# Moving the layer-norm statistics tail of the pipelined RWKV stage from the Vector engine to ScalarE and GpSimd, and reordering the ScalarE period

A Trainium2 kernel in raw Bass, reviewed for correctness before it was run.

## The reference

~~~python
import numpy as np
import jax
import jax.numpy as jnp
def _softmax(x, axis=-1):
    return jax.nn.softmax(x, axis=axis)
def _gelu(x):
    return jax.nn.gelu(x, approximate=True)
def _silu(x):
    return jax.nn.silu(x)
def _sigmoid(x):
    return jax.nn.sigmoid(x)
def _layernorm(x, axis=-1, eps=1e-05):
    m = jnp.mean(x, axis=axis, keepdims=True)
    v = jnp.var(x, axis=axis, keepdims=True)
    return (x - m) / jnp.sqrt(v + eps)
def _scatter_add(tgt, idx, src, axis=0):
    return tgt.at[idx].add(src)
def _segment_sum(src, seg, n):
    return jax.ops.segment_sum(src, seg, n)
kernel_name = 'mk_seq_postln_d1_jaxref_r4_17ef04'
def setup_inputs(seed: int=0):
    np.random.seed(seed)
    _w = jnp.asarray
    def _L0_attn_setup():
        import jax, jax.numpy as jnp
        import numpy as np
        from jax import lax
        SHIFT = 1
        GAMMA = 0.25
        def q_shift_1d(x, shift=SHIFT, gamma=GAMMA):
            B, T, C = x.shape
            c1 = int(C * gamma)
            c2 = int(C * gamma * 2)
            fwd = jnp.pad(x[:, :T - shift, :c1], ((0, 0), (shift, 0), (0, 0)))
            bwd = jnp.pad(x[:, shift:, c1:c2], ((0, 0), (0, shift), (0, 0)))
            return jnp.concatenate([fwd, bwd, x[:, :, c2:]], axis=-1)
        def wkv_scan(w, u, k, v):
            B, T, C = k.shape
            ew = jnp.exp(w)
            def step(carry, kv):
                a, b = carry
                kt, vt = kv
                eku = jnp.exp(u + kt)
                out = (a + eku * vt) / (b + eku)
                ek = jnp.exp(kt)
                return ((a * ew + ek * vt, b * ew + ek), out)
            k_t = jnp.moveaxis(k, 1, 0)
            v_t = jnp.moveaxis(v, 1, 0)
            init = (jnp.zeros((B, C), k.dtype), jnp.zeros((B, C), k.dtype))
            _, ys = lax.scan(step, init, (k_t, v_t))
            return jnp.moveaxis(ys, 0, 1)
        key = jax.random.key(seed)
        ks = jax.random.split(key, 10)
        B, T, C = (8, 1024, 256)
        s = 1.0 / np.sqrt(C)
        return {'x': jax.random.normal(ks[0], (B, T, C), jnp.float32), 'Wk': jax.random.normal(ks[1], (C, C), jnp.float32) * s, 'Wv': jax.random.normal(ks[2], (C, C), jnp.float32) * s, 'Wr': jax.random.normal(ks[3], (C, C), jnp.float32) * s, 'Wo': jax.random.normal(ks[4], (C, C), jnp.float32) * s, 'spatial_decay': jax.random.normal(ks[5], (C,), jnp.float32), 'spatial_first': jax.random.normal(ks[6], (C,), jnp.float32), 'mix_k': jax.random.uniform(ks[7], (C,), jnp.float32), 'mix_v': jax.random.uniform(ks[8], (C,), jnp.float32), 'mix_r': jax.random.uniform(ks[9], (C,), jnp.float32)}
    _L0_attn_in = _L0_attn_setup()
    def _L0_ffn_setup():
        import jax, jax.numpy as jnp
        import numpy as np
        B, S, D, H, F = (4, 1024, 256, 16, 1024)
        CAP = 0.125
        ROPE_BASE = 10000.0
        def rmsnorm(x, g):
            return x * jax.lax.rsqrt(jnp.mean(x * x, -1, keepdims=True) + 1e-06) * g
        def rope(t, pos):
            hd = t.shape[-1]
            inv = 1.0 / ROPE_BASE ** (jnp.arange(0, hd, 2, dtype=jnp.float32) / hd)
            f = pos[:, None, :, None].astype(jnp.float32) * inv
            emb = jnp.concatenate([f, f], axis=-1)
            cos, sin = (jnp.cos(emb), jnp.sin(emb))
            rot = jnp.concatenate([-t[..., hd // 2:], t[..., :hd // 2]], axis=-1)
            return t * cos + rot * sin
        key = jax.random.key(seed)
        ks = jax.random.split(key, 9)
        scale = 0.02
        x = jax.random.normal(ks[0], (B, S, D), jnp.float32)
        causal = jnp.where(jnp.tril(jnp.ones((S, S), bool)), 0.0, -1000000000.0).astype(jnp.float32)
        attention_mask = jnp.broadcast_to(causal[None, None], (B, 1, S, S))
        position_ids = jnp.broadcast_to(jnp.arange(S, dtype=jnp.int32), (B, S))
        return {'x': x, 'attention_mask': attention_mask, 'position_ids': position_ids, 'router_w': jax.random.normal(ks[1], (D, 1), jnp.float32) * scale, 'router_b': jnp.zeros((1,), jnp.float32), 'wq': jax.random.normal(ks[2], (D, D), jnp.float32) * scale, 'wk': jax.random.normal(ks[3], (D, D), jnp.float32) * scale, 'wv': jax.random.normal(ks[4], (D, D), jnp.float32) * scale, 'wo': jax.random.normal(ks[5], (D, D), jnp.float32) * scale, 'w1': jax.random.normal(ks[6], (D, F), jnp.float32) * scale, 'w2': jax.random.normal(ks[7], (F, D), jnp.float32) * scale, 'ln1': jnp.ones((D,), jnp.float32), 'ln2': jnp.ones((D,), jnp.float32)}
    _L0_ffn_in = _L0_ffn_setup()
    _d = {'L0_attn_x': _L0_attn_in['x'], 'L0_attn_Wk': _L0_attn_in['Wk'], 'L0_attn_Wv': _L0_attn_in['Wv'], 'L0_attn_Wr': _L0_attn_in['Wr'], 'L0_attn_Wo': _L0_attn_in['Wo'], 'L0_attn_spatial_decay': _L0_attn_in['spatial_decay'], 'L0_attn_spatial_first': _L0_attn_in['spatial_first'], 'L0_attn_mix_k': _L0_attn_in['mix_k'], 'L0_attn_mix_v': _L0_attn_in['mix_v'], 'L0_attn_mix_r': _L0_attn_in['mix_r'], 'L0_ffn_attention_mask': _L0_ffn_in['attention_mask'], 'L0_ffn_position_ids': _L0_ffn_in['position_ids'], 'L0_ffn_router_w': _L0_ffn_in['router_w'], 'L0_ffn_router_b': _L0_ffn_in['router_b'], 'L0_ffn_wq': _L0_ffn_in['wq'], 'L0_ffn_wk': _L0_ffn_in['wk'], 'L0_ffn_wv': _L0_ffn_in['wv'], 'L0_ffn_wo': _L0_ffn_in['wo'], 'L0_ffn_w1': _L0_ffn_in['w1'], 'L0_ffn_w2': _L0_ffn_in['w2'], 'L0_ffn_ln1': _L0_ffn_in['ln1'], 'L0_ffn_ln2': _L0_ffn_in['ln2']}
    _x0 = _d['L0_attn_x']
    _d['L0_attn_x'] = jax.random.normal(jax.random.fold_in(jax.random.key(seed), 1), (32, 512, 256), dtype=_x0.dtype)
    del _x0
    return _d
def reference(L0_attn_x, L0_attn_Wk, L0_attn_Wv, L0_attn_Wr, L0_attn_Wo, L0_attn_spatial_decay, L0_attn_spatial_first, L0_attn_mix_k, L0_attn_mix_v, L0_attn_mix_r, L0_ffn_attention_mask, L0_ffn_position_ids, L0_ffn_router_w, L0_ffn_router_b, L0_ffn_wq, L0_ffn_wk, L0_ffn_wv, L0_ffn_wo, L0_ffn_w1, L0_ffn_w2, L0_ffn_ln1, L0_ffn_ln2):
    def _L0_attn_ref(x, Wk, Wv, Wr, Wo, spatial_decay, spatial_first, mix_k, mix_v, mix_r):
        import jax, jax.numpy as jnp
        import numpy as np
        from jax import lax
        SHIFT = 1
        GAMMA = 0.25
        def q_shift_1d(x, shift=SHIFT, gamma=GAMMA):
            B, T, C = x.shape
            c1 = int(C * gamma)
            c2 = int(C * gamma * 2)
            fwd = jnp.pad(x[:, :T - shift, :c1], ((0, 0), (shift, 0), (0, 0)))
            bwd = jnp.pad(x[:, shift:, c1:c2], ((0, 0), (0, shift), (0, 0)))
            return jnp.concatenate([fwd, bwd, x[:, :, c2:]], axis=-1)
        def wkv_scan(w, u, k, v):
            B, T, C = k.shape
            ew = jnp.exp(w)
            def step(carry, kv):
                a, b = carry
                kt, vt = kv
                eku = jnp.exp(u + kt)
                out = (a + eku * vt) / (b + eku)
                ek = jnp.exp(kt)
                return ((a * ew + ek * vt, b * ew + ek), out)
            k_t = jnp.moveaxis(k, 1, 0)
            v_t = jnp.moveaxis(v, 1, 0)
            init = (jnp.zeros((B, C), k.dtype), jnp.zeros((B, C), k.dtype))
            _, ys = lax.scan(step, init, (k_t, v_t))
            return jnp.moveaxis(ys, 0, 1)
        B, T, C = x.shape
        xx = q_shift_1d(x)
        xk = x * mix_k + xx * (1.0 - mix_k)
        xv = x * mix_v + xx * (1.0 - mix_v)
        xr = x * mix_r + xx * (1.0 - mix_r)
        k = jnp.einsum('btc,oc->bto', xk, Wk)
        v = jnp.einsum('btc,oc->bto', xv, Wv)
        r = jnp.einsum('btc,oc->bto', xr, Wr)
        sr = jax.nn.sigmoid(r)
        wkv_out = wkv_scan(spatial_decay / T, spatial_first / T, k, v)
        return jnp.einsum('btc,oc->bto', sr * wkv_out, Wo)
    def _L0_ffn_ref(x, attention_mask, position_ids, router_w, router_b, wq, wk, wv, wo, w1, w2, ln1, ln2):
        import jax, jax.numpy as jnp
        import numpy as np
        B, S, D, H, F = (4, 1024, 256, 16, 1024)
        CAP = 0.125
        ROPE_BASE = 10000.0
        def rmsnorm(x, g):
            return x * jax.lax.rsqrt(jnp.mean(x * x, -1, keepdims=True) + 1e-06) * g
        def rope(t, pos):
            hd = t.shape[-1]
            inv = 1.0 / ROPE_BASE ** (jnp.arange(0, hd, 2, dtype=jnp.float32) / hd)
            f = pos[:, None, :, None].astype(jnp.float32) * inv
            emb = jnp.concatenate([f, f], axis=-1)
            cos, sin = (jnp.cos(emb), jnp.sin(emb))
            rot = jnp.concatenate([-t[..., hd // 2:], t[..., :hd // 2]], axis=-1)
            return t * cos + rot * sin
        b, s, d = x.shape
        hd = d // H
        weights = (x @ router_w)[..., 0] + router_b[0]
        k = int(CAP * s)
        topv, topi = jax.lax.top_k(weights, k)
        thr = topv[:, -1]
        sel_mask = (weights > thr[:, None]).astype(x.dtype)
        kc = k - 1
        sel_idx = jnp.sort(topi[:, :kc], axis=1)
        bidx = jnp.arange(b)[:, None]
        x_sel = x[bidx, sel_idx]
        pos_sel = position_ids[bidx, sel_idx]
        w_sel = weights[bidx, sel_idx]
        m = attention_mask[:, 0]
        m_sel = m[bidx[:, :, None], sel_idx[:, :, None], sel_idx[:, None, :]]
        hn = rmsnorm(x_sel, ln1)
        def heads(t):
            return t.reshape(b, kc, H, hd).transpose(0, 2, 1, 3)
        q = rope(heads(hn @ wq), pos_sel)
        kk = rope(heads(hn @ wk), pos_sel)
        v = heads(hn @ wv)
        sc = jnp.einsum('bhqd,bhkd->bhqk', q, kk) / np.sqrt(hd).astype(np.float32)
        sc = sc + m_sel[:, None]
        a = jax.nn.softmax(sc, axis=-1)
        o = jnp.einsum('bhqk,bhkd->bhqd', a, v).transpose(0, 2, 1, 3).reshape(b, kc, d) @ wo
        x1 = x_sel + o
        x2 = x1 + jax.nn.gelu(rmsnorm(x1, ln2) @ w1) @ w2
        proc = x2 * w_sel[..., None]
        out = jnp.zeros_like(x).at[bidx, sel_idx].set(proc)
        return out + x * (1.0 - sel_mask)[..., None]
    x = L0_attn_x
    x = _layernorm(x + _L0_attn_ref(x, L0_attn_Wk, L0_attn_Wv, L0_attn_Wr, L0_attn_Wo, L0_attn_spatial_decay, L0_attn_spatial_first, L0_attn_mix_k, L0_attn_mix_v, L0_attn_mix_r), axis=-1)
    x = _layernorm(x + _L0_ffn_ref(x, L0_ffn_attention_mask, L0_ffn_position_ids, L0_ffn_router_w, L0_ffn_router_b, L0_ffn_wq, L0_ffn_wk, L0_ffn_wv, L0_ffn_wo, L0_ffn_w1, L0_ffn_w2, L0_ffn_ln1, L0_ffn_ln2), axis=-1)
    return x
_drawn_inputs = setup_inputs
def setup_inputs(seed=0):
    import zlib
    import numpy as np
    out = dict(_drawn_inputs(seed))
    spreads = {'L0_ffn_ln1': (1.0, 0.6), 'L0_ffn_ln2': (1.0, 0.6)}
    factors = {'L0_attn_spatial_decay': 8.0,
     'L0_attn_spatial_first': 64.0,
     'L0_attn_mix_k': 2.955,
     'L0_attn_mix_r': 4.559,
     'L0_ffn_router_w': 4.003,
     'L0_ffn_wq': 8.0,
     'L0_ffn_wk': 8.0,
     'L0_ffn_wv': 8.0,
     'L0_ffn_wo': 8.0,
     'L0_ffn_w1': 4.089,
     'L0_ffn_w2': 4.006}
    for name, (base, spread) in spreads.items():
        noise = np.random.default_rng([zlib.crc32(name.encode()), seed]).standard_normal(out[name].shape)
        drawn = base * np.exp(spread * noise) if base else spread * noise
        out[name] = jnp.asarray(drawn.astype(out[name].dtype))
    for name, factor in factors.items():
        out[name] = (out[name] * factor).astype(out[name].dtype)
    return out
~~~

## The kernel before

This version passed the check below.

Parts that the change does not touch are left out, as marked.

~~~python
import concourse.bass as bass
from concourse import mybir
from contextlib import ExitStack
import numpy as np
def rwkv_then_selected_block_kernel(nc, x_chan, w_attn, columns, mask_rows, positions,
                                    router_w, router_b, w_qk, w_v, w_o, w_up, w_down,
                                    out):
    fp32 = mybir.dt.float32
    i32 = mybir.dt.int32
    u32 = mybir.dt.uint32
    ALU = mybir.AluOpType
    ACT = mybir.ActivationFunctionType
    AX = mybir.AxisListType
    P = 128
    B, C, T = x_chan.shape
    CC = C // P
    TJ = T // P
    HALF = C // 4
    EPS = 1e-5
    RING = 4
    DEN_EXP = 32
    LN2 = 0.6931471805599453
    K = T // 8
    KC = K - 1
    NP = B // 2
    H, HD = 16, 16
    F = w_up.shape[1]
    FC = F // P
    GP = 2
    NG = NP // GP
    NA = 9
    SA = 2 * NA
    S = 1024
    MB = positions.shape[1] // TJ
    TWO_PI_INV = 0.15915494309189535
    C1, C2, C3 = 6.28125, 0.0019340515136718750, 1.2556659146474e-06
    PI = 3.1415925
    HALF_PI = 1.5707963267948966
    MAGIC = 12582912.0
    NEG = -3.0e38
    ctx = ExitStack()
    with ctx:
        def sb(name, shape, dt=fp32):
            return ctx.enter_context(nc.sbuf_tensor(name, shape, dt))
        def sem(name):
            return ctx.enter_context(nc.semaphore(name))
# ... lines 47 to 62 left out
        lnbias = sb("lnbias", [P, 2])
        MEAN, VAR, DOT, VE, VN, S1, S2 = range(7)
        stats_all = sb("stats_all", [P, B, TJ, 7])
        weights = sb("weights", [P, TJ, B])
        meansq = sb("meansq", [P, B, TJ])
# ... lines 68 to 70 left out
        ARENA = 27520
# ... lines 72 to 88 left out
        st6 = both(TJ, 6)
        stat = both(TJ, 7)
        nm = both(TJ)
        xc = [place(CC, T) for _ in range(RING)]
        xm = both(3, T)
# ... lines 94 to 101 left out
        LAST = 5 * T
# ... lines 103 to 107 left out
        NT = MB * TJ * HD // 2
# ... lines 109 to 111 left out
        ps = ctx.enter_context(nc.psum_tensor("ps", [P, 8, 512], fp32))
        f32r = mybir.dt.float32r
        OHS = NP * TJ * P
# ... lines 115 to 185 left out
        VB = RING * H * 34
# ... lines 187 to 233 left out
        bn_done = sem("bn_done")
        aggr_done = sem("aggr_done")
        t2_done = sem("t2_done")
        s2_done = sem("s2_done")
        nm_done = sem("nm_done")
        rows_done = sem("rows_done")
        values_picked = sem("values_picked")
# ... lines 241 to 243 left out
        dve_chain = sem("dve_chain")
        stats_kept = sem("stats_kept")
        meansq_ready = sem("meansq_ready")
        rms_ln = sem("rms_ln")
# ... lines 248 to 331 left out
        DEPTH = 4
        LOOPED = 5
# ... lines 334 to 342 left out
        PICK = 16
# ... lines 344 to 347 left out
        class At:
# ... lines 349 to 352 left out
            def back(self, d):
                return At(self.i, self.k - d, self.ring)
            def exists(self):
                return not isinstance(self.n, int) or 0 <= self.n < B
            def below(self, count):
# ... lines 358 to 366 left out
        def _(sp):
# ... lines 368 to 383 left out
            def period(at):
                if at.back(-2).exists():
                    load_channels(at.back(-2))
                if at.had(4) and at.back(4).exists():
                    store_rows(at.back(4))
            sp.dma_start(ptok[:, :], positions).then_inc(pos_in, 16)
# ... lines 390 to 403 left out
            sp.dma_start(w_stage.rearrange("p (c o) -> p c o", o=C), w_down.rearrange("(c p) o -> p c o", p=P)).then_inc(w_staged, 16)
        @block.gpsimd
        def _(pool):
            g = nc.gpsimd
            g.memset(ident[:, :], 0.0).then_inc(ident_made, 1)
            pool.wait_ge(ident_made, 1)
            g.affine_select(out=ident[:, :], in_=ident[:, :], compare_op=ALU.not_equal, fill=1.0,
                            base=0, pattern=[[-1, P]], channel_multiplier=1).then_inc(ident_made, 1)
            g.memset(mhalf[:, :], -0.5).then_inc(consts_made, 1)
            g.memset(zero_col[:, :], 0.0).then_inc(consts_made, 1)
            g.memset(ones[:, :], 1.0).then_inc(ones_made, 1)
            g.memset(lnbias[:, 0:1], -DEN_EXP * LN2).then_inc(consts_made, 1)
            g.memset(lnbias[:, 1:2], 1e-6).then_inc(consts_made, 1)
            g.iota(pcol_i[:, :], pattern=[[0, 1]], base=0, channel_multiplier=1).then_inc(iotas_made, 1)
            g.iota(seq_i[:, :], pattern=[[2, NP]], base=0, channel_multiplier=0).then_inc(iotas_made, 1)
            g.iota(slot_i[:, :], pattern=[[1, K]], base=1, channel_multiplier=0).then_inc(iotas_made, 1)
            for d in range(HD // 2):
                g.memset(inv[:, d:d + 1], float(1.0 / np.float32(10000.0) ** np.float32(2.0 * d / HD))).then_inc(inv_made, 1)
            g.memset(blk[:, :], 0.25).then_inc(blk_made, 1)
            pool.wait_ge(blk_made, 1)
            g.affine_select(out=blk[:, :], in_=blk[:, :], compare_op=ALU.is_ge, fill=0.0, base=0,
                            pattern=[[-HD, P // HD]], channel_multiplier=1).then_inc(blk_made, 1)
            pool.wait_ge(blk_made, 2)
            g.affine_select(out=blk[:, :], in_=blk[:, :], compare_op=ALU.is_ge, fill=0.0, base=HD - 1,
                            pattern=[[HD, P // HD]], channel_multiplier=-1).then_inc(blk_made, 1)
            pool.wait_ge(consts_made, 4)
            pool.wait_ge(small_in, 3 * 16)
            def differences_of(s):
                pool.wait_ge(chan_in[s.k], 48 * (s.i + 1))
                pool.wait_ge(scaled, s.n)
                g.tensor_tensor(diff[:, :], xc[s.k][:, 0, :], xs[s.k][:, :], ALU.subtract).then_inc(diff_made, 1)
            def mixes_of(s):
                pool.wait_ge(scaled, s.n + 1)
                for m in range(3):
                    last = g.tensor_tensor(xm[s.par][:, m, :], xm[s.par][:, m, :], xs[s.k][:, :], ALU.add)
                last.then_inc(mixed, 1)
            def log_sum_of(s):
                pool.wait_ge(ld_done, s.n + 1)
                pool.wait_ge(ls_done, s.n + 1)
                g.tensor_tensor(ld[s.par][:, :, :], ld[s.par][:, :, :], er[s.par][:, :, :], ALU.add).then_inc(sum_done, 1)
            def gate_of(s):
                pool.wait_ge(num_done, s.n + 1)
                pool.wait_ge(rec_done, s.n + 1)
                if s.had(2):
                    pool.wait_ge(y_ready, s.n - 1)
                g.tensor_tensor(gg[s.par][:, :, :], num[s.par][:, :, :], ld[s.par][:, :, :], ALU.mult).then_inc(g_ready, 1)
            def scale_of(s):
                pool.wait_ge(t2_done, s.n + 1)
                if s.had(2):
                    pool.wait_ge(rows_done, s.n - 1)
                g.tensor_tensor(stat[s.par][:, :, S1:S2 + 1], stat[s.par][:, :, VE:VN + 1], mhalf[:, 0:2 * TJ].rearrange("p (j a) -> p j a", a=2), ALU.pow).then_inc(s2_done, 1)
            pool.wait_ge(mixed, 1)
            def gather_rows(q, batch):
                pool.wait_ge(idx_ready, batch)
                for k in range(RING):
                    pool.wait_ge(row_out[k], 16 * len(range(k, SA if q < NA else B, RING)))
                g.indirect_dma_start(xsel(q), None, out_rows[0:SA * T, :] if q < NA else out_rows,
                                     bass.IndirectOffsetOnAxis(ap=row_i[:, q:q + 1], axis=0)).then_inc(rows_in[q % 8], 16)
            def gather_mask(q):
                if q >= 3:
                    pool.wait_ge(mt_turned, q - 2)
                g.indirect_dma_start(mrow[q % 3], None, mask_rows,
                                     bass.IndirectOffsetOnAxis(ap=msk_i[:, q:q + 1], axis=0)).then_inc(mrow_in[q % 3], 16)
            def normed(q):
                pool.wait_ge(rows_in[q % 8], 16 * (q // 8 + 1))
                if q >= 2:
                    pool.wait_ge(hn_turned, q - 1)
                g.tensor_scalar(hn[q % 2], xsel(q), slotval[:, q, 2:3], None, ALU.mult).then_inc(hn_made, 1)
            def x_of(q):
                pool.wait_ge(hn_made, q + 1)
                g.tensor_scalar(xsel(q), xsel(q), slotval[:, q, 0:1], None, ALU.mult).then_inc(x_made, 1)
            def rope_end(q):
                pool.wait_ge(rope_part, q + 1)
                dst = rq[q % 2].rearrange("p (h a d) -> p h a d", a=2, d=HD // 2)
                tmp = rtmp.rearrange("p (h a d) -> p h a d", a=2, d=HD // 2)
                for half, op in ((0, ALU.subtract), (1, ALU.add)):
                    last = g.tensor_tensor(dst[:, :, half, :], dst[:, :, half, :], tmp[:, :, half, :], op)
                last.then_inc(rope_done, 1)
            def normed2(q):
                pool.wait_ge(rstd2_done, q + 1)
                if q >= 2:
                    pool.wait_ge(hn2_turned, q - 1)
                g.tensor_scalar(hn2[q % 2], x1[:, q, :], norm2[q % 2][:, 2:3], None, ALU.mult).then_inc(hn2_made, 1)
            def value_tiles_cleared():
                pool.wait_ge(mixed, B)
                for k in range(RING):
                    g.memset(vblk[k], 0.0).then_inc(zeros_made, 1)
                pool.wait_ge(zeros_made, RING)
                pool.wait_ge(which_half, 1)
                for k in range(RING):
                    g.tensor_copy(vblk[k].rearrange("p b (n d) -> p (b n) d", d=34)[:, :, 32:34], hind[:, :].unsqueeze(1).to_broadcast([P, H, 2])).then_inc(zeros_made, 1)
            def split_weight(n):
                hi, lo = ((wup_hi, wup_lo), (wdn_hi, wdn_lo))[n // 4]
                part = slice(512 * (n % 4), 512 * (n % 4 + 1))
                pool.wait_ge(w_rounded, n // 2 + 1)
                g.tensor_tensor(lo.rearrange("p c o -> p (c o)")[:, part], w_stage[:, part], hi.rearrange("p c o -> p (c o)")[:, part].bitcast(fp32),
                                ALU.subtract).then_inc(w_split, 1)
            def period(at):
                nxt = at.back(-1)
                if nxt.exists():
                    differences_of(nxt)
                if at.had(1) and at.back(1).exists():
                    gate_of(at.back(1))
                if nxt.exists():
                    mixes_of(nxt)
                if at.had(3) and at.back(3).exists():
                    scale_of(at.back(3))
                if at.exists():
                    log_sum_of(at)
                if not isinstance(at.n, int):
# ... lines 514 to 557 left out
            def store_group(n):
                pool.wait_ge(outr_ready, n + 1)
                for q in range(GP * n, GP * (n + 1)):
                    g.indirect_dma_start(out_rows, bass.IndirectOffsetOnAxis(ap=row_i[:, q:q + 1], axis=0),
                                         outr[:, q, :], None).then_inc(scattered, 16)
            for group in range(NG):
                pool.wait_ge(x2_var_ready, group + 1)
# ... lines 565 to 570 left out
        def _(pe):
# ... lines 572 to 575 left out
            def projections(s):
                pe.wait_ge(mixed, s.n + 1)
                for m, bank, ready, used in ((0, psK, k_ready, den_done), (1, psV, v_ready, num_done), (2, psR, r_ready, clamp_done)):
                    if s.had(1):
                        pe.wait_ge(used, s.n)
                    if m == 2 and isinstance(s.n, int):
                        selection_read(s.n)
                    for o in range(CC):
# ... lines 584 to 598 left out
            def period(at):
                if at.exists():
                    projections(at)
                if at.had(1) and at.back(1).exists():
                    outputs(at.back(1))
                if isinstance(at.n, int):
# ... lines 605 to 803 left out
            def up(g):
                pe.wait_ge(h2_split, g.n + 1)
                for k in range(FC // 2):
                    if g.had(1):
                        pe.wait_ge(gelu_done, FC // 2 * (g.n - 1) + k + 1)
                    for h in range(2):
                        chunk = slice((2 * k + h) * P, (2 * k + h + 1) * P)
                        for c in range(CC):
                            for t, (w, x) in enumerate(((wup_hi, h2_hi), (wup_hi, h2_lo), (wup_lo, h2_hi))):
                                last = mm(ps[:, k, h * GP * P:(h + 1) * GP * P], w[:, c, chunk], x[g.par][:, c, :],
                                          start=(c == 0 and t == 0), stop=(c == CC - 1 and t == 2))
                    last.then_inc(up_ready, 1)
            def down(g):
# ... lines 817 to 819 left out
                for i in range(GP):
                    for f in range(FC):
                        for t, (x, w) in enumerate(((u_hi, wdn_hi), (u_hi, wdn_lo), (u_lo, wdn_hi))):
                            last = mm(ps[:, 4 + g.par, i * C:(i + 1) * C], x[:, f, i * P:(i + 1) * P], w[:, f, :],
                                      start=(f == 0 and t == 0), stop=(f == FC - 1 and t == 2))
                last.then_inc(down_ready, 1)
            def mlp_period(g):
                if g.back(-1).below(NG):
                    up(g.back(-1))
                down(g)
            pe.wait_ge(w_split, 8)
            up(At(0, 0, 2))
            by_twos(pe, NG, mlp_period)
        @block.scalar
        def _(act):
            a = nc.scalar
            act.wait_ge(ang_ready, 1)
            a.activation(trt, trn, ACT.Sin).then_inc(sin_done, 1)
            a.preload_act_table_set("natural_log_exp_and_others")
            act.wait_ge(small_in, 3 * 16)
            a.activation(euw[:, :, :], uw, ACT.Exp, scale=1.0 / T).then_inc(eu_made, 1)
            act.wait_ge(consts_made, 4)
            def exp_k_of(s):
                act.wait_ge(k_ready, s.n + 1)
                if s.had(1):
                    act.wait_ge(ekv_done, s.n)
                a.activation(ek[:, :, :], psK[:, :, :], ACT.Exp).then_inc(ek_done, 1)
                a.activation(psK[:, :, :], psK[:, :, :], ACT.Exp).then_inc(ekp_done, 1)
            def exp_r_of(s):
                act.wait_ge(r_ready, s.n + 1)
                a.activation(psR[:, :, :], psR[:, :, :], ACT.Exp, scale=-1.0).then_inc(er_done, 1)
            def ln_den_of(s):
                act.wait_ge(den_done, s.n + 1)
                if s.had(2):
                    act.wait_ge(g_ready, s.n - 1)
                a.activation(ld[s.par][:, :, :], den[s.par][:, :, :], ACT.Ln, scale=2.0 ** -DEN_EXP).then_inc(ld_done, 1)
            def ln_gate_of(s):
                act.wait_ge(clamp_done, s.n + 1)
                a.activation(er[s.par][:, :, :], er[s.par][:, :, :], ACT.Ln, bias=1.0).then_inc(ls_done, 1)
            def reciprocal_of(s):
                act.wait_ge(sum_done, s.n + 1)
                a.activation(ld[s.par][:, :, :], ld[s.par][:, :, :], ACT.Exp, scale=-1.0, bias=lnbias[:, 0:1]).then_inc(rec_done, 1)
            def differences_scaled(s):
                act.wait_ge(diff_made, s.n + 1)
                if s.had(2):
                    act.wait_ge(r_ready, s.n - 1)
                for m in range(3):
                    last = a.activation(xm[s.par][:, m, :], diff[:, :], ACT.Copy, scale=mix[:, m:m + 1])
                last.then_inc(scaled, 1)
            def evacuation_of(s):
                act.wait_ge(y_ready, s.n + 1)
                if s.had(RING):
                    act.wait_ge(row_out[s.k], 16 * s.i)
                a.activation(xt[s.k][:, :, :], psY[:, :, :], ACT.Copy).then_inc(y_read, 1)
            def rows_of(s):
                act.wait_ge(nm_done, s.n + 1)
                for j in range(TJ):
                    last = a.activation(xt[s.k][:, j, :], xt[s.k][:, j, :], ACT.Identity,
                                        scale=stat[s.par][:, j, S2:S2 + 1], bias=nm[s.par][:, j:j + 1])
                last.then_inc(rows_done, 1)
            def rms_of(s0, s1):
                act.wait_ge(meansq_ready, 1 if s0 == 0 else 2)
                a.activation(meansq[:, s0:s1, :], meansq[:, s0:s1, :], ACT.Ln, bias=lnbias[:, 1:2]).then_inc(rms_ln, 1)
                act.wait_ge(rms_ln, 1 if s0 == 0 else 2)
                a.activation(meansq[:, s0:s1, :], meansq[:, s0:s1, :], ACT.Exp, scale=-0.5).then_inc(rms_done, 1)
            def period(at):
                if at.had(1) and at.back(1).exists():
                    reciprocal_of(at.back(1))
                if at.exists():
                    exp_k_of(at)
                if at.back(-1).exists():
                    differences_scaled(at.back(-1))
                if at.exists():
                    exp_r_of(at)
                    ln_den_of(at)
                if at.had(4) and at.back(4).exists():
                    rows_of(at.back(4))
                if at.exists():
                    ln_gate_of(at)
                if at.had(1) and at.back(1).exists():
                    evacuation_of(at.back(1))
                if isinstance(at.n, int) and at.n == 22:
                    rms_of(0, SA)
            periods(act, period)
            last_periods(period, past=B + 2)
            def hnT_copy(at):
                act.wait_ge(hn_turned, at.n + 1)
                if at.had(2):
                    act.wait_ge(v_projected, at.n - 1)
                for c in range(CC):
                    last = a.activation(hnT[at.par][:, c, :], ps[:, 5, c * P:(c + 1) * P], ACT.Copy, scale=gains[:, 0, c:c + 1])
                last.then_inc(hnT_done, 1)
            def v_copy(at):
                act.wait_ge(v_projected, at.n + 1)
                if at.had(RING):
                    act.wait_ge(pv_ready, at.n - RING + 1)
                for b in range(2):
                    for h in range(2):
                        dst = vblk[at.k][h * K:(h + 1) * K, b, :].rearrange("p (n d) -> p n d", d=34)[:, :, h * HD:(h + 1) * HD]
                        src = ps[b * K:(b + 1) * K, 4, 0:C].rearrange("p (n d) -> p n d", d=2 * HD)[:, :, h * HD:(h + 1) * HD]
                        last = a.activation(dst, src, ACT.Copy)
                last.then_inc(vblk_done, 1)
            def exp_p(at):
                act.wait_ge(sub_done, at.n + 1)
                if at.had(2):
                    act.wait_ge(p_turned, at.n - 1)
                a.activation(pr[at.par][:, :, 0:KC], sc[:, :, 0:KC], ACT.Exp).then_inc(exp_done, 1)
            def q_copy(at):
                act.wait_ge(qk_turned, at.n + 1)
                if at.had(2):
                    act.wait_ge(scores_ready, at.n - 1)
                a.activation(qT[at.par].rearrange("p c k -> p (c k)"), ps[:, 5, 0:CC * P], ACT.Copy).then_inc(qT_done, 1)
            def k_copy(at):
                for h in range(2):
                    last = a.activation(kblk[at.par][:, :, h * P:(h + 1) * P], ps[:, 5, CC * P:2 * CC * P].rearrange("p (c k) -> p c k", c=CC),
                                        ACT.Copy, scale=bm[:, h:h + 1])
                last.then_inc(kblk_done, 1)
            def pT_copy(at):
                act.wait_ge(p_turned, at.n + 1)
                if at.had(2):
                    act.wait_ge(pv_ready, at.n - 1)
                a.activation(pT[at.par].rearrange("p n k -> p (n k)"), ps[:, 0:2, :].rearrange("p b k -> p (b k)"), ACT.Copy).then_inc(pT_done, 1)
            def oT_copy(at):
                act.wait_ge(o_turned, at.n + 1)
                a.activation(oT[at.par].rearrange("p c k -> p (c k)"), ps[:, 6, 0:C], ACT.Copy).then_inc(oT_done, 1)
            def norm2_of(at):
                act.wait_ge(x1_done, at.n + 1)
                a.activation(squares, x1[:, at.n, :], ACT.Square, accum_out=norm2[at.par][:, 0:1]).then_inc(ssq2_done, 1)
                act.wait_ge(ssq2_done, at.n + 1)
                a.activation(norm2[at.par][:, 1:2], norm2[at.par][:, 0:1], ACT.Ln, scale=1.0 / C, bias=lnbias[:, 1:2]).then_inc(ln2_done, 1)
                act.wait_ge(ln2_done, at.n + 1)
                a.activation(norm2[at.par][:, 2:3], norm2[at.par][:, 1:2], ACT.Exp, scale=-0.5).then_inc(rstd2_done, 1)
            def weight_rounded(n):
                hi = (wup_hi, wdn_hi)[n // 2]
                part = slice(1024 * (n % 2), 1024 * (n % 2 + 1))
                act.wait_ge(w_staged, 16 * (n // 2 + 1))
                if n == 2:
                    act.wait_ge(mask_picked, NP)
                a.activation(hi.rearrange("p c o -> p (c o)")[:, part], w_stage[:, part], ACT.Copy).then_inc(w_rounded, 1)
            def mask_keep(at):
                act.wait_ge(mask_picked, at.n + 1)
                for b in range(2):
                    block = slice(b * K, (b + 1) * K)
                    last = a.activation(mall[block, at.n, :], ps[block, 7, 384 + b * K:384 + (b + 1) * K], ACT.Copy)
                last.then_inc(mall_done, 1)
            def h2T_copy(at):
                act.wait_ge(hn2_turned, at.n + 1)
                for c in range(CC):
                    last = a.activation(h2T[:, c, bass.ts(at.n, P)], ps[:, 7, c * P:(c + 1) * P], ACT.Copy, scale=gains[:, 1, c:c + 1])
                last.then_inc(h2T_done, 1)
            def att_period(n):
# ... lines 971 to 1014 left out
        def _(dve):
# ... lines 1016 to 1026 left out
            HF = HD // 2
# ... lines 1028 to 1032 left out
            v.tensor_scalar(trn[:, 0, :], ang, TWO_PI_INV, 0.25, ALU.mult, ALU.add)
            link(v.tensor_scalar(trn[:, 1, :], ang, TWO_PI_INV, None, ALU.mult))
            link(v.tensor_scalar(trn, trn, MAGIC, MAGIC, ALU.add, ALU.subtract))
            twice = ang.unsqueeze(1).to_broadcast([P, 2, NT])
            link(v.scalar_tensor_tensor(trt, trn, -C1, twice, ALU.mult, ALU.add))
            link(v.scalar_tensor_tensor(trt, trn, -C2, trt, ALU.mult, ALU.add))
            link(v.scalar_tensor_tensor(trt, trn, -C3, trt, ALU.mult, ALU.add))
            link(v.tensor_scalar(trt[:, 0, :], trt[:, 0, :], HALF_PI, None, ALU.add))
            v.tensor_scalar(trn, trt, PI, -PI, ALU.min, ALU.max).then_inc(ang_ready, 1)
            dve.wait_ge(small_in, 3 * 16)
            dve.wait_ge(chan_in[0], 48)
            v.tensor_tensor(diff[:, :], xc[0][:, 0, :], xs[0][:, :], ALU.subtract).then_inc(diff_made, 1)
            dve.wait_ge(diff_made, 1)
            for m, done in enumerate((None, scaled, mixed)):
                last = v.scalar_tensor_tensor(xm[0][:, m, :], diff[:, :], mix[:, m:m + 1], xs[0][:, :], ALU.mult, ALU.add)
                if done is not None:
                    last.then_inc(done, 1)
            v.memset(ewb[:, :, :], 1.0).then_inc(ewb_made, 1)
# ... lines 1051 to 1054 left out
            link(v.tensor_copy(pcol[:, 0:1], pcol_i[:, :]))
            link(v.tensor_scalar(pcol[:, 1:2], pcol[:, 0:1], float(K), None, ALU.is_ge))
            v.tensor_scalar(hind[:, 0:1], pcol[:, 1:2], -1.0, 1.0, ALU.mult, ALU.add)
            v.tensor_copy(hind[:, 1:2], pcol[:, 1:2]).then_inc(which_half, 1)
            link(v.tensor_scalar(seq[:, :], seq[:, :], pcol[:, 1:2], None, ALU.add))
            v.tensor_scalar(rowb[:, :], seq[:, :], float(T), None, ALU.mult)
            v.tensor_scalar(mskb[:, :], seq[:, :], float(MB - 1), float(S // T * S), ALU.min, ALU.mult)
            v.tensor_scalar(slot_no[:, :], slot_no[:, :], float(KC), None, ALU.min)
            for j in range(TJ):
                last = v.tensor_scalar(tcol[:, j:j + 1], pcol[:, 0:1], float(j * P), None, ALU.add)
            link(last)
            v.tensor_copy(tokval[:, :, :, 3], tcol[:, :].unsqueeze(1).to_broadcast([P, B, TJ]))
# ... lines 1067 to 1074 left out
            for c in range(CC):
                v.tensor_scalar(ewb[:, c, :], ewb[:, c, :], euw[:, 1, c:c + 1], None, ALU.mult).then_inc(ewb_made, 1)
            v.bn_stats(rwst[:, 0:6], rwb[:, :]).then_inc(rw_chain, 1)
            dve.wait_ge(rw_chain, 1)
            v.bn_aggr(rwst[:, 6:8], rwst[:, 0:6]).then_inc(rw_chain, 1)
            dve.wait_ge(rw_chain, 2)
            v.tensor_scalar(rwb[:, :], rwb[:, :], rwst[:, 6:7], None, ALU.subtract).then_inc(rw_chain, 1)
            dve.wait_ge(rw_chain, 3)
            dve.wait_ge(ewb_made, 1 + CC)
            dve.wait_ge(first_col, 2)
            def den_scan_of(s):
                dve.wait_ge(ekp_done, s.n + 1)
                for c in range(CC):
                    last = v.tensor_tensor_scan(bb[:, c, 1:T], ewb[:, c, 0:T - 1], psK[:, c, 0:T - 1], 0.0, ALU.mult, ALU.add)
                last.then_inc(scan_b_done, 1)
            def products_of(s):
                dve.wait_ge(v_ready, s.n + 1)
                dve.wait_ge(ek_done, s.n + 1)
                v.tensor_tensor(psV[:, :, :], ek[:, :, :], psV[:, :, :], ALU.mult).then_inc(ekv_done, 1)
            def den_of(s):
                if s.had(2):
                    dve.wait_ge(ld_done, s.n - 1)
                dve.wait_ge(scan_b_done, s.n + 1)
                for c in range(CC):
                    last = v.scalar_tensor_tensor(den[s.par][:, c, :], psK[:, c, :], euw[:, 0, c:c + 1], bb[:, c, :], ALU.mult, ALU.add)
                last.then_inc(den_done, 1)
            def clamp_of(s):
                dve.wait_ge(er_done, s.n + 1)
                if s.had(2):
                    dve.wait_ge(sum_done, s.n - 1)
                v.tensor_scalar(er[s.par][:, :, :], psR[:, :, :], 2.0 ** 62, None, ALU.min).then_inc(clamp_done, 1)
            def num_of(s):
                dve.wait_ge(ekv_done, s.n + 1)
                for c in range(CC):
                    v.tensor_tensor_scan(aa[:, c, 1:T], ewb[:, c, 0:T - 1], psV[:, c, 0:T - 1], 0.0, ALU.mult, ALU.add).then_inc(scan_a_done, 1)
                if s.had(2):
                    dve.wait_ge(g_ready, s.n - 1)
                for c in range(CC):
                    dve.wait_ge(scan_a_done, CC * s.n + c + 1)
                    last = v.scalar_tensor_tensor(num[s.par][:, c, :], psV[:, c, :], euw[:, 0, c:c + 1], aa[:, c, :], ALU.mult, ALU.add)
                last.then_inc(num_done, 1)
            def statistics_of(s):
                par = s.par
                dve.wait_ge(y_read, s.n + 1)
                if s.had(2):
                    dve.wait_ge(stats_kept, s.n - 1)
                for j in range(TJ):
                    last = v.bn_stats(st6[par][:, j, :], xt[s.k][:, j, :])
                last.then_inc(bn_done, 1)
                for j in range(TJ):
                    if j == 0:
                        dve.wait_ge(num_done, min(s.n + 3, B) if isinstance(s.n, int) else s.n + 3)
                    if j == TJ - 1:
                        dve.wait_ge(bn_done, s.n + 1)
                    v.tensor_tensor_reduce((aa, bb)[j // 2][:, j % 2, 1:1 + C], xt[s.k][:, j, :], rwb[:, :], 1.0, 0.0, ALU.mult, ALU.add,
                                           stat[par][:, j, 2:3])
                for j in range(TJ):
                    last = v.bn_aggr(stat[par][:, j, 0:2], st6[par][:, j, :])
                last.then_inc(aggr_done, 1)
                dve.wait_ge(aggr_done, s.n + 1)
                v.tensor_scalar(stat[par][:, :, VE], stat[par][:, :, VAR], EPS, None, ALU.add)
                v.tensor_scalar(stat[par][:, :, VN], stat[par][:, :, VAR], 1.0 + EPS / 4, EPS * EPS / 4, ALU.mult, ALU.add).then_inc(t2_done, 1)
            def shift_of(s):
                dve.wait_ge(s2_done, s.n + 1)
                v.scalar_tensor_tensor(nm[s.par][:, :], stat[s.par][:, :, MEAN], -1.0, stat[s.par][:, :, S2], ALU.mult, ALU.mult).then_inc(nm_done, 1)
                v.tensor_copy(stats_all[:, s.n, :, :], stat[s.par][:, :, :]).then_inc(stats_kept, 1)
            def period(at):
                if at.exists():
                    den_scan_of(at)
                    den_of(at)
                    products_of(at)
                    clamp_of(at)
                    num_of(at)
                if isinstance(at.n, int):
                    selection(at.n)
                if at.had(2) and at.back(2).exists():
                    statistics_of(at.back(2))
                if at.had(3) and at.back(3).exists():
                    shift_of(at.back(3))
            def token_weights(s0, s1):
                group = slice(s0, s1)
                dve.wait_ge(stats_kept, s1)
                dot, var, sc1, vn, sc2 = (stats_all[:, group, :, i] for i in (DOT, VAR, S1, VN, S2))
                w = weights[:, :, group].rearrange("p j b -> p b j")
                v.tensor_tensor(w, dot, sc1, ALU.mult)
                v.tensor_tensor(meansq[:, group, :], var, sc1, ALU.mult)
                link(v.tensor_tensor(tokval[:, group, :, 0], vn, sc2, ALU.mult))
                v.tensor_scalar(w, w, rbb[:, 0:1], None, ALU.add).then_inc(w_ready, 1)
                v.tensor_tensor(meansq[:, group, :], meansq[:, group, :], sc1, ALU.mult).then_inc(meansq_ready, 1)
                link(v.tensor_tensor(tokval[:, group, :, 0], tokval[:, group, :, 0], sc1, ALU.mult))
                v.tensor_copy(tokval[:, group, :, 1], w)
            def token_halves(s0, s1):
                group = slice(s0, s1)
                dve.wait_ge(rms_done, 1 if s0 == 0 else 2)
                link(v.tensor_tensor(tokval[:, group, :, 2], tokval[:, group, :, 0], meansq[:, group, :], ALU.mult))
                hi, lo = tok_halves[:, group, :, 0:4], tok_halves[:, group, :, 4:8]
                link(v.tensor_copy(hi, tokval[:, group, :, :]))
                v.tensor_tensor(lo, tokval[:, group, :, :], hi.bitcast(fp32), ALU.subtract).then_inc(toks_split, 1)
            def weights_copied(ns, split):
                dve.wait_ge(w_turned, 2 if split else 1)
                if split:
                    for j in range(TJ):
                        last = v.tensor_copy(wsrc[0:ns, j * P:(j + 1) * P], ps[32 * j:32 * j + ns, 6, 256:256 + P])
                else:
                    last = v.tensor_copy(wsrc[0:ns, :], ps[0:ns, 4, :])
                last.then_inc(w_copied, 1)
                dve.wait_ge(w_copied, 2 if split else 1)
            def top_round(ns, n):
                eight = slice(8 * n, 8 * n + 8)
                before = wsrc if n == 0 else wseq[(n - 1) % 2]
                link(v.max(topv[0:ns, eight], before[0:ns, :]))
                if n < K // 8 - 1:
                    link(v.match_replace(wseq[n % 2][0:ns, :], topv[0:ns, eight], before[0:ns, :], NEG))
            def slots_chosen(ns, part):
                rows = slice(0, ns)
                last, one = topv[rows, KC - 1:KC], ones[rows, :].to_broadcast([ns, T])
                e, c = wseq[0][rows, :], wseq[1][rows, :]
                if part == 0:
                    v.tensor_copy(thr_rows[rows, :], topv[rows, K - 1:K].to_broadcast([ns, K]))
                    v.tensor_scalar(e, wsrc[rows, :], last, None, ALU.is_equal)
                    link(v.tensor_scalar(ties[rows, 0:KC], topv[rows, 0:KC], last, None, ALU.is_equal))
                    v.tensor_tensor_scan(c, one, e, 0.0, ALU.mult, ALU.add)
                    link(v.reduce_sum(need[rows, :], ties[rows, 0:KC], AX.X))
                    link(v.scalar_tensor_tensor(e, c, need[rows, 0:1], e, ALU.is_le, ALU.mult))
                else:
                    link(v.scalar_tensor_tensor(e, wsrc[rows, :], last, e, ALU.is_gt, ALU.add))
                    link(v.tensor_tensor_scan(c, one, e, 0.0, ALU.mult, ALU.add))
                    v.tensor_tensor(e, e, c, ALU.mult).then_inc(slots_ready, 1)
            def slots_copied_of(ns, bank, col):
                q0 = 0 if ns == SA else NA
# ... lines 1205 to 1388 left out
            def finish(g):
# ... lines 1390 to 1406 left out
                dve.wait_ge(x2_aggr_done, g.n + 1)
                v.tensor_scalar(f[:, :, 8], f[:, :, 7], EPS, None, ALU.add).then_inc(x2_var_ready, 1)
                dve.wait_ge(x2_pow_done, g.n + 1)
                for i in range(GP):
# ... lines 1411 to 1417 left out
def kernel(**inputs):
# ... lines 1419 to 1424 left out
    arrays = {
        "x_chan": x.transpose(0, 2, 1),
        "w_attn": np.stack([np.asarray(inputs["L0_attn_" + n]).T for n in ("Wk", "Wv", "Wr", "Wo")]),
        "columns": np.concatenate(
            [np.asarray(inputs["L0_" + n]).reshape(-1, 128).T for n in ("attn_spatial_first", "attn_spatial_decay", "ffn_ln1", "ffn_ln2")]
            + [np.asarray(inputs["L0_attn_mix_" + n])[:128, None] for n in "kvr"], axis=1),
        "mask_rows": np.asarray(inputs["L0_ffn_attention_mask"]).reshape(-1, 512),
        "positions": np.asarray(inputs["L0_ffn_position_ids"])[:, :512].reshape(-1, 128).T,
# ... lines 1433 to 1441 left out
    aps = [nc.dram_tensor(n, a.shape, mb.dt.from_np(a.dtype), kind="ExternalInput").ap() for n, a in arrays.items()]
    out = nc.dram_tensor("out", x.shape, mb.dt.float32, kind="ExternalOutput").ap()
# ... lines 1444 to 1446 left out
~~~

## The change

The change takes small per-sequence statistics work off the Vector engine in the software-pipelined first stage. ScalarE now forms the two shifted variances and negates the mean in `variances_of`. GpSimd, after its `pow`, forms `nm` as negated mean times `S2` and copies the statistics into `stats_all`. ScalarE also issues `exp_k_of` first in its period, so that the Vector engine's denominator scan can start sooner.

~~~diff
--- before.py
+++ after.py
@@ -451,8 +451,11 @@
                 pool.wait_ge(t2_done, s.n + 1)
                 if s.had(2):
                     pool.wait_ge(rows_done, s.n - 1)
                 g.tensor_tensor(stat[s.par][:, :, S1:S2 + 1], stat[s.par][:, :, VE:VN + 1], mhalf[:, 0:2 * TJ].rearrange("p (j a) -> p j a", a=2), ALU.pow).then_inc(s2_done, 1)
+                pool.wait_ge(s2_done, s.n + 1)
+                g.tensor_tensor(nm[s.par][:, :], stat[s.par][:, :, MEAN], stat[s.par][:, :, S2], ALU.mult).then_inc(nm_done, 1)
+                g.tensor_copy(stats_all[:, s.n, :, :], stat[s.par][:, :, :]).then_inc(stats_kept, 1)
             pool.wait_ge(mixed, 1)
             def gather_rows(q, batch):
                 pool.wait_ge(idx_ready, batch)
                 for k in range(RING):
@@ -870,8 +873,13 @@
                 act.wait_ge(y_ready, s.n + 1)
                 if s.had(RING):
                     act.wait_ge(row_out[s.k], 16 * s.i)
                 a.activation(xt[s.k][:, :, :], psY[:, :, :], ACT.Copy).then_inc(y_read, 1)
+            def variances_of(s):
+                act.wait_ge(aggr_done, s.n + 1)
+                a.activation(stat[s.par][:, :, VE], stat[s.par][:, :, VAR], ACT.Copy, bias=EPS)
+                a.activation(stat[s.par][:, :, VN], stat[s.par][:, :, VAR], ACT.Copy, scale=1.0 + EPS / 4, bias=EPS * EPS / 4)
+                a.activation(stat[s.par][:, :, MEAN], stat[s.par][:, :, MEAN], ACT.Copy, scale=-1.0).then_inc(t2_done, 1)
             def rows_of(s):
                 act.wait_ge(nm_done, s.n + 1)
                 for j in range(TJ):
                     last = a.activation(xt[s.k][:, j, :], xt[s.k][:, j, :], ACT.Identity,
@@ -882,14 +890,16 @@
                 a.activation(meansq[:, s0:s1, :], meansq[:, s0:s1, :], ACT.Ln, bias=lnbias[:, 1:2]).then_inc(rms_ln, 1)
                 act.wait_ge(rms_ln, 1 if s0 == 0 else 2)
                 a.activation(meansq[:, s0:s1, :], meansq[:, s0:s1, :], ACT.Exp, scale=-0.5).then_inc(rms_done, 1)
             def period(at):
+                if at.exists():
+                    exp_k_of(at)
                 if at.had(1) and at.back(1).exists():
                     reciprocal_of(at.back(1))
-                if at.exists():
-                    exp_k_of(at)
                 if at.back(-1).exists():
                     differences_scaled(at.back(-1))
+                if at.had(3) and at.back(3).exists():
+                    variances_of(at.back(3))
                 if at.exists():
                     exp_r_of(at)
                     ln_den_of(at)
                 if at.had(4) and at.back(4).exists():
@@ -1130,15 +1140,8 @@
                                            stat[par][:, j, 2:3])
                 for j in range(TJ):
                     last = v.bn_aggr(stat[par][:, j, 0:2], st6[par][:, j, :])
                 last.then_inc(aggr_done, 1)
-                dve.wait_ge(aggr_done, s.n + 1)
-                v.tensor_scalar(stat[par][:, :, VE], stat[par][:, :, VAR], EPS, None, ALU.add)
-                v.tensor_scalar(stat[par][:, :, VN], stat[par][:, :, VAR], 1.0 + EPS / 4, EPS * EPS / 4, ALU.mult, ALU.add).then_inc(t2_done, 1)
-            def shift_of(s):
-                dve.wait_ge(s2_done, s.n + 1)
-                v.scalar_tensor_tensor(nm[s.par][:, :], stat[s.par][:, :, MEAN], -1.0, stat[s.par][:, :, S2], ALU.mult, ALU.mult).then_inc(nm_done, 1)
-                v.tensor_copy(stats_all[:, s.n, :, :], stat[s.par][:, :, :]).then_inc(stats_kept, 1)
             def period(at):
                 if at.exists():
                     den_scan_of(at)
                     den_of(at)
@@ -1148,10 +1151,8 @@
                 if isinstance(at.n, int):
                     selection(at.n)
                 if at.had(2) and at.back(2).exists():
                     statistics_of(at.back(2))
-                if at.had(3) and at.back(3).exists():
-                    shift_of(at.back(3))
             def token_weights(s0, s1):
                 group = slice(s0, s1)
                 dve.wait_ge(stats_kept, s1)
                 dot, var, sc1, vn, sc2 = (stats_all[:, group, :, i] for i in (DOT, VAR, S1, VN, S2))
~~~

## The check

The check is the build for the chip, then a run in the instruction-level simulator with its race detector on. The run must end, and the outputs must be finite and agree with the reference within bounds. The ways it can end:

A. it passes
B. a data race: two accesses to the same memory (SBUF, PSUM or DRAM) that nothing orders, a PSUM bank conflict among them
C. a semaphore race: a wait that different increments can meet, or an increment or clear that is not ordered with a wait and can change what the wait sees
D. deadlock or hang: instructions wait on each other for ever, whether the build finds the cycle, the simulator stops, or the run times out
E. NaN or inf turns up in an output or on the way
F. wrong values: finite, but they differ from the reference by more than the check allows
G. a read of memory that was never written or still holds another tile's data, or an access out of bounds
H. the build refuses the kernel: no space, an operand or instruction that the hardware rules do not allow, or a check of the builder such as low-precision accumulation
I. the chip stops the program with an error

## The review, before the run

**Arithmetic.** `VE` = VAR + EPS and `VN` = VAR·(1+EPS/4) + EPS²/4 are unchanged. `nm` = (−MEAN)·S2 equals the old `MEAN * -1.0 * S2`. `stats_all` now holds a negated mean, but `token_weights` reads only DOT, VAR, S1, VN and S2. Safe in the code shown.

**Operands.** `ACT.Copy` is given immediate scale and bias; other shown ScalarE calls take non-trivial biases from `lnbias`, so a builder refusal keeps a small chance. GpSimd touches only SBUF here. The run-time index `stats_all[:, s.n, :, :]` moves from one looping engine to another.

**`stat[par]`.**
- DVE writes MEAN, VAR and DOT, and `aggr_done` on the last `bn_aggr` covers the earlier DVE writes.
- ScalarE waits `aggr_done, s.n + 1`. Its third instruction raises `t2_done`, which covers the two before it.
- GpSimd waits `t2_done`, then its own `s2_done`, before it reads S2.
- - Reuse by DVE two sequences later is held by `dve.wait_ge(stats_kept, s.n - 1)`, which now follows the GpSimd copy and, through `t2_done`, the ScalarE reads and writes of `variances_of`.

No race found.

**`nm[par]`.** GpSimd overwrites it only after `rows_done, s.n - 1`, so `rows_of(s-2)` has read it. Safe.

**Semaphores.** `t2_done`, `nm_done` and `stats_kept` each still have one incrementing engine and one increment per sequence. Safe.

**Reordered `exp_k_of`.** In period n it needs `k_ready` n+1 and `ekv_done` n. These come from PE `projections(n)` and DVE `products_of(n-1)`, and neither needs `reciprocal_of(n-1)`. No cycle.

**Steady state.** ScalarE period n waits for `statistics_of(n-3)`, which DVE runs in period n−1. That call needs `y_read` n−1−1 = n−2 (ScalarE period n−2) and `stats_kept` n−4 (GpSimd period n−2). GpSimd `scale_of(n-3)` in period n needs ScalarE period n only as far as `variances_of`. No cycle. The first token batch needs `stats_kept` 18, supplied by GpSimd and ScalarE in period 20, which is also fine.

**Drain of the pipeline: the place that deserves the least trust.** With B = 32, `variances_of(at.back(3))` handles sequence 31 at n = 34. The shown part of ScalarE's drain is `last_periods(period, past=B + 2)`. Read as an exclusive end, its last period is n = 33, where `variances_of` reaches only sequence 30 and `rows_of` only sequence 29.

The old code tolerated this cut. `scale_of(31)` needed `rows_done` 30, which period 33 supplies, and `t2_done` 32 came from DVE. Only `rows_of(30)` and `rows_of(31)` remained for ScalarE, to be issued somewhere in its unshown tail.

`t2_done` 32 now has to come from ScalarE as well, and the change does not touch that tail.
- If the tail calls `rows_of` directly, `variances_of(31)` is never issued and `t2_done` stops at 31.
- If the tail first calls `rms_of(SA, B)`, there is a closed cycle. That call waits `meansq_ready` 2, from `token_weights(SA, B)`, which waits `stats_kept` 32. That needs GpSimd `scale_of(31)`, which waits `t2_done` 32, and the increment sits behind `rms_of` on ScalarE.
- Attention work placed first could block likewise if its GpSimd part sits behind `scale_of(31)`.

In the blocked cases GpSimd stops at `pool.wait_ge(t2_done, 32)`. DVE then stops at `stats_kept` 32, and ScalarE stops at `rms_of`, at `nm_done` 32 or at a wait of the attention work placed first. The kernel survives only if `past` is inclusive, or if the tail runs `period` for n = 34 before anything that depends on the second token batch. No shown line establishes either.

**Arena reuse.** `stat` and `nm` have new accessors. Later overlays are probably behind `stats_kept` or `row_out`, but the placement is not shown.

Chances: A 26%, B 4%, C 1%, D 58%, E 1%, F 3%, G 1%, H 5%, I 1%.

Forecast: D

## The result

The version failed with a data race.

~~~text
RaceCondition: Single-core race (core 0)
WRITE(arena) without proper synchronization with prior op WRITE(arena) which is DVE instruction #87, but this WRITE is only synchronized with DVE instructions through #82.
Prior Instruction I-5887 : DVE TENSOR_TENSOR_REDUCE out=[dt.float32@arena_set+15473:[[27520, 128], [1, 256]], dt.float32@arena_set+4160:[[27520, 128], [1, 1]]] in=[dt.float32@arena_set+512:[[27520, 128], [1, 256]], dt.float32@rwb_set:[[256, 128], [1, 256]], 0, 1] isa_opcode=174 verify=True op_name=TENSOR_TENSOR_REDUCE rd1_en=True subdim=0 shape=CustomDveShape.TTSS imm2=0.0 row=1 perf_max=0 stateful=False 
Current Instruction I-5895 : DVE TensorScalarPtr wait:S[ekp_done]>=4 out=[dt.float32@arena_set+15473:[[27520, 128], [1, 511]]] in=[dt.float32@ewb_set:[[1024, 128], [1, 511]], 0, dt.float32@ps_set:[[4096, 128], [1, 511]]] op0=AluOpType.mult reverse0=False op1=AluOpType.add reverse1=False apply_transpose=False is_tensor_scalar_addr=False is_scalar_tensor_tensor=True is_tensor_tensor_scan=True negate_second_output=False 
~~~

## Why

**The fault.** The change deletes this line from the end of `statistics_of` on the Vector engine:

`dve.wait_ge(aggr_done, s.n + 1)`

It stood in front of the two variance instructions and looked as if it served only them. It also ordered a second set of writes. Earlier in `statistics_of` the dot products put their full-width result, which no line shown reads, into the scan buffers:

`v.tensor_tensor_reduce((aa, bb)[j // 2][:, j % 2, 1:1 + C], ...`

With TJ = 4, j = 0 and 1 write `aa`, and j = 2 and 3 write `bb`. The next period opens with `den_scan_of`, which writes `bb[:, c, 1:T]`. Its only wait is `dve.wait_ge(ekp_done, s.n + 1)`.

**The message, counted out.** The current instruction waits `S[ekp_done]>=4`, so it is `den_scan_of(3)`. Its inputs begin at offset 0 of `ewb` and `ps`, so c = 0, and its 511 columns are `bb[:, 0, 1:512]`. The prior write starts at the same address with 256 columns, so it is `bb[:, 0, 1:257]`, which is j = 2. The Vector period before period 3 is period 2, whose `statistics_of(at.back(2))` handles sequence 0.

**Why `ekp_done` does not order the two.** `exp_k_of(3)` waits `k_ready` 4 and `ekv_done` 3. The Vector work behind these is `den_of(2)` and `products_of(2)`, and ScalarE's own earlier wait in `ln_gate_of(2)` reaches `clamp_of(2)`. All three precede `statistics_of(0)` in Vector period 2. ScalarE does wait for `aggr_done` 1, in `variances_of(0)`, but it issues that after `exp_k_of(3)` in the same period, so `ekp_done` 4 does not carry it.

The last Vector wait on its own work in `statistics_of` is now `dve.wait_ge(bn_done, s.n + 1)`. That covers the `bn_stats` instructions and nothing after them. "Only synchronized with DVE instructions through #82" fits this. The exact mapping of the numbers to lines is not settled.

Before the change, the deleted wait was met by the last `bn_aggr`, which comes after all four dot products. Every later scan was therefore ordered behind them. Against the next period's scans the `aa` half stays covered: `num_of` waits `ekv_done, s.n + 1`, raised by a Vector instruction of the new period. Of the two buffers, only `bb` is exposed to those scans, for c = 0 (j = 2) and, by the same reading, for c = 1 (j = 3). The last periods, which run `statistics_of` without scans, are not worked out here.

**Smallest repair (not run).** **Smallest repair of this race, the drain of the pipeline aside (not run).** Put `dve.wait_ge(aggr_done, s.n + 1)` back after `last.then_inc(aggr_done, 1)` in `statistics_of`, and leave the variance work on ScalarE. This is a real ordering: the wait is met only when the last `bn_aggr` is done, and by the detector's own accounting that takes in the earlier Vector instructions. It cannot block, because the increment comes earlier in the same engine's program. Writing the unused products to a buffer of their own would also remove this pair, if the arena has room.

**Not involved.** The GpSimd lines for `nm` and `stats_all`, the negated mean and the arithmetic of `variances_of` play no part. Nor does moving `exp_k_of` ahead of `reciprocal_of`: `reciprocal_of(2)` depends on sequence 2's gate work, which also precedes `statistics_of(0)`, so the old order would not have covered the pair.

**Not settled.** The run stopped at period 3. It says nothing about the drain of the pipeline or about the final values.

## On a chip

No harm on a chip is shown. The Trainium skill's "VectorE: DVE Perf Modes" says the drain after each Vector instruction does not make a same-engine read-after-write safe without a semaphore, but its measurements are of reads, and one intervening Vector instruction removed the staleness. Here two writes are at issue, with another dot product and four `bn_aggr` between them in the code, so a late write that spoils `bb` is neither demonstrated nor ruled out.

## The review in hindsight

The review missed the fault. The gap shows under `stat[par]`: "`aggr_done` on the last `bn_aggr` covers the earlier DVE writes", followed by "No race found." The first statement is right for ScalarE, which now does the waiting. It was not asked what the Vector engine lost when its own wait on `aggr_done` was deleted.

For memory, the review traced the small tiles `stat` and `nm`. It never listed the wide output of `tensor_tensor_reduce`, `(aa, bb)[j // 2][:, j % 2, 1:1 + C]`, which shares memory with the scans.

The code showed the need before any run. The Vector program waits on its own semaphores throughout, for example `dve.wait_ge(scan_b_done, s.n + 1)` in `den_of` and `dve.wait_ge(bn_done, s.n + 1)` in `statistics_of`. Taking the next writer of `bb`, `den_scan_of`, and following its single wait on `ekp_done` back to `products_of` of the previous sequence shows that it stops short of `statistics_of`.

The forecast of a deadlock rested on a ScalarE tail that is left out. The run stopped far earlier, so that suspicion is neither confirmed nor refuted.

## What to carry to other kernels

When a change moves work to another engine and deletes the wait that preceded it, list everything that wait ordered on the engine that loses it, not only the inputs of the moved instructions. Include unused full-width outputs that are parked in a buffer with another job. For each such buffer, find the next readers and writers, on the same engine and on others, and follow their waits back: program order alone did not satisfy the race detector here, and a wait that passes through another engine counts only as far as that engine had itself waited before it raised the semaphore.
